# A change to a kernel

A Trainium2 kernel in raw Bass. Each change is traced through the code before it is run; then its result is given, and at the end why.

## The kernel

This version passes the check below. Parts that the changes do not touch are left out, as marked.

~~~python
from contextlib import ExitStack
import concourse.bass as bass
from concourse import mybir
P = 128
ALU = mybir.AluOpType
ACT = mybir.ActivationFunctionType
F32 = mybir.dt.float32
BF16 = mybir.dt.bfloat16
F16 = mybir.dt.float16
I32 = mybir.dt.int32
AX = mybir.AxisListType.X
RMAX = bass.bass_isa.ReduceOp.max
RADD = bass.bass_isa.ReduceOp.add
# ... lines 14 to 17 left out
GB = 4
SLOTS = 16
BPW = 3
TILES = 5
def gnn_program(nc, x, adj, weight, bias, node_w, edge_w, W1, out):
    N, D = x.shape
    NB = N // P
    NG = NB // GB
    assert NG % 2 == 0 and NG >= 4
    KD = D // P
    DY = D + 1
    DYP = DY + 3
# ... lines 30 to 33 left out
    KEY = 256
    BITS = N // KEY
    UNITS = 2
    UW = N // UNITS
    GT = GB * TILES
# ... lines 39 to 46 left out
    with ExitStack() as ctx:
        def sb(name, shape, dt=F32):
            return ctx.enter_context(nc.sbuf_tensor(name, shape, dt))
        def sem(name):
            return ctx.enter_context(nc.semaphore(name))
        bank = [ctx.enter_context(nc.psum_tensor(f"bank{i}", [P, CH], F32)) for i in range(8)]
        ident = sb("ident", [P, P])
        rhs_g = sb("rhs_g", [P, KD, DY])
# ... lines 55 to 57 left out
        eps_t = sb("eps_t", [P, 1])
        GXW = 3 * D // 2
        gx = sb("gx", [P, NB, GXW])
        gx_b = gx[:, :, :].rearrange("p b c -> p (b c)").bitcast(BF16).rearrange("p (b c) -> p b c", b=NB)
        x1 = gx[:, :, 0:D]
        logit = sb("logit", [P, NB])
        natt = sb("natt", [P, NB])
        alpha = sb("alpha", [P, NB])
        col = sb("col", [P, 24, NB])
# ... lines 67 to 77 left out
        fs = sb("fs", [P, 4, D])
        work = sb("work", [P, WORK])
        def arena(off, *shape, dt=F32):
            n = 1
            for s in shape:
# ... lines 83 to 87 left out
            if len(shape) == 2:
                v = v.rearrange("p (a b) -> p a b", a=shape[0])
            if len(shape) == 3:
                v = v.rearrange("p (a b c) -> p a b c", a=shape[0], b=shape[1])
            return v, off + words
        bar = sem("bar")
        bars = {}
        def barrier(eng):
            n = bars.get(eng, 0) + 1
# ... lines 97 to 107 stand in the diff
                    g = 2 * j + k
                    body((g + 3, 1 - k), (g + 2, k), (g + 1, 1 - k), (g, k))
            for n in range(3 + (NG - 3) // 2 * 2, NG + 3):
                step(n)
        grp = lambda g: bass.ds(g * GB, GB) if not isinstance(g, int) else slice(g * GB, g * GB + GB)
        at = lambda b, n=1: bass.ds(b, n) if not isinstance(b, int) else slice(b, b + n)
        class Front:
            def __init__(self, t):
# ... lines 116 to 125 left out
        f0 = Front("f0")
# ... lines 127 to 140 left out
        def front_std(a, f, g):
            a.wait_ge(f.var, g + 1)
            a.activation(std[:, :], mv[:, :, 1], ACT.Sqrt, bias=eps_t[:, 0:1])
# ... lines 144 to 181 left out
        s_ewTc = sem("s_ewTc")
        s_eet = sem("s_eet")
        s_hi = sem("s_hi")
        s_rest = sem("s_rest")
        s_mid = sem("s_mid")
        s_restfree = sem("s_restfree")
        s_th = [sem("s_th0"), sem("s_th1")]
# ... lines 189 to 194 stand in the diff
        em, o = arena(o, N)
        ad, o = arena(o, N)
        pt, o = arena(o, 2, CH)
        stg, o = arena(o, D)
        gT, o = arena(o, KD, P)
        xr, o = arena(o, D)
        ag, o = arena(o, D)
        agT, o = arena(o, KD, P)
        sc, o = arena(o, 8)
        assert o <= WORK, o
        A = {n: sem("ga_" + n) for n in (
            "hn", "staged", "stage_free", "setT", "setTc", "adj", "x", "done", "gT", "gTc", "scores",
            "masked", "max", "exp", "weights", "pt", "ptc", "agg", "aggc", "aggT", "aggTc", "proj")}
        def ga_sp(e):
            e.dma_start(hn, th_r).then_inc(A["hn"], 16)
            with e.Fori(0, NB) as i:
                e.wait_ge(A["done"], i + 1)
                e.dma_start(ad, adj[bass.ds(i * P, P), :]).then_inc(A["adj"], 16)
                e.dma_start(xr, x[bass.ds(i * P, P), :]).then_inc(A["x"], 16)
            e.wait_ge(A["done"], NB + 1)
        def ga_dve(d):
            d.sem_inc(A["done"], 1)
            d.sem_inc(A["masked"], 2)
            d.wait_ge(A["hn"], 16)
            with d.Fori(0, NB) as t:
                d.wait_ge(A["stage_free"], t + 1)
                d.tensor_copy(stg, hn[:, bass.ds(t, 1), :])
                d.drain().then_inc(A["staged"], 1)
            with d.Fori(0, NB) as i:
                d.wait_ge(A["adj"], 16 * (i + 1))
# ... lines 225 to 242 left out
                d.tensor_tensor(sc[:, 4:5], sc[:, 3:4], natt[:, bass.ds(i, 1)], ALU.mult)
                d.drain()
                d.wait_ge(A["proj"], i + 1)
                d.scalar_tensor_tensor(x1[:, bass.ds(i, 1), :], bank[7][:, 0:D], sc[:, 4:5], xr, ALU.mult, ALU.add)
                d.drain().then_inc(A["done"], 1)
        def ga_pe(t):
            t.sem_inc(A["stage_free"], 1)
            with t.Fori(0, NB) as i:
                t.wait_ge(A["staged"], i + 1)
# ... lines 252 to 255 left out
                t.sem_inc(A["setT"], 1)
            t.wait_ge(A["setTc"], NB + 1)
            with t.Fori(0, NB) as i:
                for r in range(KD):
                    for c in range(KD):
                        last = t.matmul(bank[2][:, r * P:(r + 1) * P], rhs_g[:, c, r * P:(r + 1) * P],
                                        hnT[:, c, bass.ds(i * P, P)], start=(c == 0), stop=(c == KD - 1))
# ... lines 263 to 271 left out
                def add_chunk(c):
                    t.wait_ge(A["ptc"], NCH * i + c + 1)
                    for q in range(TPC):
                        n = c * TPC + q
                        last = t.matmul(bank[5][:, 0:D], pt[:, c % 2, q * P:(q + 1) * P], hn[:, n, :],
                                        start=(n == 0), stop=(n == NB - 1))
# ... lines 278 to 295 left out
        def ga_act(a):
            a.sem_inc(A["setTc"], 1)
            with a.Fori(0, NB) as t:
                a.wait_ge(A["setT"], t + 1)
                for c in range(KD):
                    a.activation(hnT[:, c, bass.ds(t * P, P)], bank[2][:, c * P:(c + 1) * P], ACT.Copy)
                a.drain().then_inc(A["setTc"], 1)
            with a.Fori(0, NB) as i:
                a.wait_ge(A["gT"], i + 1)
                a.activation(gT.rearrange("p a b -> p (a b)"), bank[2][:, 0:D], ACT.Copy).then_inc(A["gTc"], 1)
                a.wait_ge(A["max"], i + 1)
                a.activation(em, em, ACT.Exp, bias=sc[:, 1:2], accum_out=sc[:, 2:3]).then_inc(A["exp"], 1)
                for c in range(NCH):
                    a.wait_ge(A["pt"], NCH * i + c + 1)
                    a.activation(pt[:, c % 2, :], bank[3 + c % 2][:, :], ACT.Copy).then_inc(A["ptc"], 1)
                a.wait_ge(A["agg"], i + 1)
                a.activation(ag, bank[5][:, 0:D], ACT.Copy).then_inc(A["aggc"], 1)
                a.wait_ge(A["aggT"], i + 1)
                a.activation(agT.rearrange("p a b -> p (a b)"), bank[6][:, 0:D], ACT.Copy).then_inc(A["aggTc"], 1)
        adu, o = arena(0, 2, UNITS, UW)
        abf, o = arena(o, UNITS, UW, dt=BF16)
        gat, o = arena(o, 2 * GT, D)
        gat = gat.rearrange("p (k n) d -> p k n d", k=2)
        wid, o = arena(o, BITS, P, dt=BF16)
        idb, o = arena(o, P, dt=BF16)
        iokb, o = arena(o, KEY, dt=BF16)
        upper, o = arena(o, P, dt=BF16)
        iow, o = arena(o, EW, dt=F16)
        iok, o = arena(o, KEY)
        posc, o = arena(o, TILES)
        t16, o = arena(o, 2, GB, SLOTS)
        ia, o = arena(o, GB, SLOTS)
        ib, o = arena(o, GB, SLOTS)
        wf, o = arena(o, GB, SLOTS)
        cf, o = arena(o, GB, SLOTS)
        tp, o = arena(o, GB, SLOTS)
        r1, o = arena(o, GB, SLOTS)
        e48, o = arena(o, GB, BPW * SLOTS)
        s16, o = arena(o, GB, SLOTS)
        nv, o = arena(o, 2, GB)
        nvb, o = arena(o, GB, dt=BF16)
        cnt, o = arena(o, 2, GB, UNITS)
        ends, o = arena(o, 2, GB)
        vt, o = arena(o, GB, 2 * SLOTS + 2, dt=F16)
        oh, o = arena(o, 2 * GT, SLOTS)
        oh = oh.rearrange("p (k n) s -> p k n s", k=2)
        rr, o = arena(o, GT)
        jt, o = arena(o, GT, SLOTS)
# ... lines 344 to 346 left out
        es, o = arena(o, GB, SLOTS)
        sm, o = arena(o, 6, GB)
        pr, o = arena(o, GB, SLOTS)
        e3, o = arena(o, GT, 4, dt=BF16)
        m3, o = arena(o, GB, 4, dt=BF16)
        pe_, o = arena(o, GT)
        ot, o = arena(o, GT, P, dt=BF16)
        otp, o = arena(o, GT, P)
        am1, o = arena(o, GB, EW, dt=BF16)
        assert o <= WORK, o
        xr2 = xs
# ... lines 358 to 364 stand in the diff
        zeros = low[:, GT * 3 * SLOTS:GT * 3 * SLOTS + GB * SLOTS]
        junk = fs[:, :, :]
        idx = sb("idx", [P, NB * TILES], I32)
        first_e = sb("first_e", [P, NB])
        last_e = sb("last_e", [P, NB])
        bad = sb("bad", [P, NB])
        badc = sb("badc", [P, 2])
        ddum = sb("ddum", [P, 1])
# ... lines 373 to 375 left out
        L = {n: sem("fa_" + n) for n in (
            "conv",
            "pack",
            "key",
# ... lines 380 to 398 left out
            "otp",
# ... lines 400 to 403 left out
            "x1",
            "flag1")}
        L["adj"] = [[sem(f"fa_adj{n}{h}") for h in range(UNITS)] for n in range(2)]
        L["gat"] = [[sem(f"fa_gat{k}{b}") for b in range(GB)] for k in range(2)]
        def fast_constants(p):
            p.iota(iow, pattern=[[1, EW]], base=0, channel_multiplier=0, allow_small_or_imprecise_dtypes=True)
            p.iota(iok, pattern=[[1, KEY]], base=0, channel_multiplier=0, allow_small_or_imprecise_dtypes=True)
            p.drain()
            p.iota(posc, pattern=[[P, TILES]], base=0, channel_multiplier=1, allow_small_or_imprecise_dtypes=True)
            p.memset(wid, 0.0)
            p.tensor_copy(idb, ident[:, :])
            p.tensor_copy(iokb, iok)
            p.memset(upper, 1.0)
            p.memset(bad[:, :], 0.0)
            p.drain()
            for m in range(BITS):
                p.affine_select(out=wid[:, m, :], in_=wid[:, m, :], compare_op=ALU.not_equal, fill=float(KEY << m),
# ... lines 421 to 447 stand in the diff
                        g, k = at_
                        if b == 0:
                            a.wait_ge(L["otp"], g + 1)
                        a.wait_ge(L["ott"], GB * g + b + 1)
                        a.activation(ot[:, b * TILES:(b + 1) * TILES, :],
                                     t6b[:, 0:EW].rearrange("p (q n) -> p q n", q=TILES),
                                     ACT.Copy).then_inc(L["otc"], 1)
                def aggregate(b):
                    if ag_:
# ... lines 457 to 459 left out
                        a.activation(aT[:, b % 2, :, :].rearrange("p c n -> p (c n)"), bank[4 + b % 2][:, 0:D],
                                     ACT.Copy).then_inc(L["aggc"], 1)
                if ls and not at_:
                    a.wait_ge(s_negmax, 1)
                    a.activation(natt[:, :], logit[:, :], ACT.Exp, bias=cs(1)[:, 1:2], accum_out=cs(0)[:, 2:3])
                    a.drain().then_inc(s_exp, 1)
                for b in (0, 1):
# ... lines 467 to 473 stand in the diff
                if at_:
                    g, k = at_
                    a.wait_ge(L["smax"], g + 1)
                    for b in range(GB):
                        a.activation(pr[:, b, :], es[:, b, :], ACT.Exp, bias=sm[:, 1, b:b + 1],
                                     accum_out=sm[:, 2, b:b + 1])
                    a.drain().then_inc(L["den"], 1)
                conv(0, ahead)
                conv(1, ahead)
                if at_:
                    a.wait_ge(L["less"], g + 1)
                    a.activation(pe_, ee[:, 1, :], ACT.Exp).then_inc(L["pexp"], 1)
                    a.wait_ge(L["agg"], GB * g + 2 * GB)
                    a.wait_ge(L["pexp"], g + 1)
# ... lines 488 to 494 stand in the diff
                    g, k = ls
                    p.wait_ge(L["agg"], GB * g + 2)
                    p.wait_ge(L["idx"], g + 1)
                    p.sem_inc(s_go, 1)
                    for n in range(GT):
                        if n == GT // 2:
                            p.wait_ge(L["agg"], GB * g + GB)
                            p.sem_inc(s_go, 1)
                        p.indirect_dma_start(gat[:, k, n, :], None, table_h,
                                             bass.IndirectOffsetOnAxis(ix[:, k, n:n + 1], 0)) \
                            .then_inc(L["gat"][k][n // TILES], 16)
                    p.wait_ge(L["x1"], GB * g + GB)
                    p.dma_start(xr2[:, k, :, :], x_r[:, grp(g), :]).then_inc(L["x"], 16)
                    p.wait_ge(L["x"], 16 * (g + 1))
# ... lines 509 to 515 stand in the diff
            p.partition_all_reduce(badc[:, 1:2], badc[:, 0:1], P, RMAX)
            p.drain()
            p.tensor_copy(flag[:, :], badc[:, 1:2])
            p.drain()
        def general_if(eng, general=None, fast=None):
            f = eng.value_load(flag[0:1, 0:1], min_val=0, max_val=1)
            with eng.If(f > 0):
                if general:
                    general(eng)
                eng.nop()
            with eng.Else():
                if fast:
                    fast(eng)
# ... lines 529 to 552 stand in the diff
                    g, k = ag_
                    t.wait_ge(L["aggc"], GB * g + b + 1)
                    if b == 0:
                        t.wait_ge(L["x1"], GB * g + 2 * GB)
                    if b == 2 and at_:
                        t.wait_ge(L["otc"], GB * at_[0] + GB + 1)
                    for c in range(KD):
                        last = t.matmul(bank[7 - b // 2][:, b % 2 * D:(b % 2 + 1) * D], aT[:, b % 2, c, :], w0[:, c, :],
                                        start=(c == 0), stop=(c == KD - 1))
                    last.then_inc(L["proj"], 1)
                def ott(b):
                    if at_:
                        g, k = at_
                        if b == 0 and not ag_:
                            t.wait_ge(s_restfree, NG + 2)
                        if b == 0:
                            t.wait_ge(L["x1"], GB * g + GB)
                        t.wait_ge(L["otc"], GB * g + b + 1)
                        for q in range(TILES):
                            last = t.transpose(t6b[:, q * P:(q + 1) * P], am[:, k, b, q * P:(q + 1) * P], idb)
                        last.then_inc(L["ott"], 1)
                def aggregate(b, c):
                    if ag_:
                        g, k = ag_
                        if b == 0:
                            t.wait_ge(L["otp"], g + 2)
# ... lines 579 to 584 left out
                        for q in range(TILES):
                            n = b * TILES + q
                            last = t.matmul(bank[4 + b % 2][:, c * P:(c + 1) * P],
                                            gat[:, k, n, c * P:(c + 1) * P], otp[:, n, :],
# ... lines 589 to 591 left out
                if ls:
                    t.wait_ge(L["nv"], ls[0] + 1)
                    t.matmul(bank[2][:, 0:GB], upper, nvb, start=True, stop=True).then_inc(L["start"], 1)
                if ag_ and not (isinstance(ag_[0], int) and ag_[0] == 0):
# ... lines 596 to 600 left out
                if not at_:
                    pack(0)
                    pack(1)
                if ls:
                    g, k = ls
# ... lines 606 to 615 left out
                if at_:
                    pack(0)
                proj(1)
                if at_:
                    pack(1)
                if at_ and ag_:
                    t.wait_ge(L["aggc"], GB * ag_[0] + 2)
                def exp_g(first, last_):
                    if at_:
                        g, k = at_
                        for p in range(first, last_):
                            if p >= 3:
                                t.wait_ge(L["dot"], GT * g + 2 * (p - 3) + 2)
                            elif p == 0 and ls:
                                t.wait_ge(L["idx"], ls[0] + 1)
# ... lines 631 to 639 left out
                pack(2)
                pack(3)
                exp_g(GT // 4, GT // 4 + 2)
                pack(4)
                pack(5)
                exp_g(GT // 4 + 2, GT // 2)
                pack(6)
                pack(7)
                if at_:
# ... lines 649 to 651 left out
                    t.matmul(bank[2][:, 0:GB * SLOTS], ot[:, 0, :], zeros, start=True, stop=False)
                    for q in range(TILES):
                        for b in range(GB):
                            n = b * TILES + q
                            for v in range(3):
                                last = t.matmul(bank[2][:, b * SLOTS:(b + 1) * SLOTS], ot[:, n, :], oe[:, n, v, :],
# ... lines 658 to 660 left out
                    for c in range(KD):
                        aggregate(b, c)
                proj(2)
                proj(3)
                if at_:
                    t.wait_ge(L["m3"], g + 1)
                    for n in range(GT):
                        last = t.matmul(bank[3][:, n * 4:n * 4 + 3], am[:, k, n // TILES, n % TILES * P:
# ... lines 669 to 696 stand in the diff
                    d.scalar_tensor_tensor(es, pr, -1e30, es_sums, ALU.mult, ALU.add)
                then(d, d.tensor_copy(ti, t16[:, k, :, :]))
                if at_:
                    d.tensor_reduce(sm[:, 0, :], es, AX, ALU.max)
                then(d, d.tensor_scalar(ti, ti, KEY - 1, None, ALU.bitwise_and))
                if at_:
                    d.tensor_scalar(sm[:, 1, :], sm[:, 0, :], -1.0, None, ALU.mult)
                    d.tensor_copy(m3[:, :, 0], sm[:, 0, :])
# ... lines 705 to 710 left out
                then(d, d.tensor_tensor(wf, t16[:, k, :, :], cf, ALU.subtract))
# ... lines 712 to 717 left out
                for v in range(BPW):
                    if v + 1 < BPW:
                        d.tensor_tensor(r1, (wf, r1)[v > 0], tp, ALU.subtract)
                    then(d, d.tensor_tensor(e48[:, :, v * SLOTS:(v + 1) * SLOTS], tp, cf, ALU.add))
# ... lines 722 to 726 left out
                for b in range(GB):
                    d.match_replace(e48[:, b, :], s16[:, b, 0:8], e48[:, b, :], -1.0)
# ... lines 729 to 732 left out
                d.tensor_scalar(wf, s16, float(KEY), None, ALU.is_ge)
                d.tensor_scalar(tw, s16.bitcast(I32), 23, None, ALU.logical_shift_right)
                d.tensor_reduce(alpha[:, grp(g)], cnt[:, k, :, :], AX, ALU.add)
                then(d, d.tensor_copy(ti, s16))
                d.tensor_reduce(nv[:, k, :], wf, AX, ALU.add)
                then(d, d.tensor_scalar(ti, ti, KEY - 1, None, ALU.bitwise_and))
                d.tensor_copy(nvb, nv[:, k, :])
                d.drain().then_inc(L["nv"], 1)
                d.tensor_tensor(sm[:, 5, :], alpha[:, grp(g)], nv[:, k, :], ALU.not_equal)
# ... lines 742 to 747 stand in the diff
                d.tensor_copy(vt[:, :, 2 * SLOTS:2 * SLOTS + 1].rearrange("p b o -> p (b o)"), ends[:, 0, :])
                d.tensor_copy(first_e[:, grp(g)], ends[:, 0, :])
                then(d, d.tensor_tensor(ends[:, 1, :], ends[:, 0, :], nv[:, k, :], ALU.add))
                d.tensor_copy(last_e[:, grp(g)], ends[:, 1, :])
                d.scalar_tensor_tensor(bad[:, grp(g)], ends[:, 1, :], float(EW), sm[:, 5, :], ALU.is_gt, ALU.max)
                for b in range(GB):
                    d.tensor_scalar(am1[:, b, :], iow, ends[:, 1, b:b + 1], None, ALU.is_lt)
# ... lines 755 to 758 left out
                for v in range(2):
# ... lines 760 to 762 left out
                    d.tensor_tensor(rr[:, half].rearrange("p (b q) -> p b q", q=TILES), bc(posc, [P, 2, TILES], 1),
                                    sel[:, :, 32].rearrange("p (b q) -> p b q", q=TILES), ALU.subtract)
                    d.tensor_copy(jt[:, half, :], sel[:, :, SLOTS:2 * SLOTS])
                d.drain()
                for v in range(2):
                    half = slice(v * GT // 2, (v + 1) * GT // 2)
                    sel = bank[2 + v][:, 0:33 * GT // 2].rearrange("p (n s) -> p n s", s=33)
                    d.scalar_tensor_tensor(jt[:, half, :], sel[:, :, 0:SLOTS], float(KEY), jt[:, half, :], ALU.mult,
                                           ALU.add)
                then(d, d.tensor_tensor(oh[:, k, :, :], bc(iok[:, 0:SLOTS], [P, GT, SLOTS], 1),
                                        bc(rr, [P, GT, SLOTS], 2), ALU.is_equal))
# ... lines 774 to 777 left out
                d.tensor_copy(idx[:, bass.ds(g * GT, GT) if not isinstance(g, int) else slice(g * GT, g * GT + GT)],
                              ix[:, k, :])
            def dots(g, k, first, last):
                for p in range(first, last):
                    for n in (2 * p, 2 * p + 1):
# ... lines 783 to 787 left out
                        d.tensor_tensor_reduce(out=junk[:, n % 4, :], in0=gat[:, k, n, :],
                                               in1=bank[EB[p % 3]][:, n % 2 * D:(n % 2 + 1) * D],
                                               scale=1.0, scalar=0.0, op0=ALU.mult, op1=ALU.add,
                                               accum_out=ee[:, 0, n:n + 1]).then_inc(L["dot"], 1)
            def by_slot(g, k):
                d.drain()
                e, r = ee[:, 0, :], ee[:, 1, :]
                then(d, d.tensor_copy(e3[:, :, 0], e))
                d.tensor_tensor(pr, bc(iok[:, 0:SLOTS], [P, GB, SLOTS], 1),
                                bc(nv[:, k, :], [P, GB, SLOTS], 2), ALU.is_ge)
                then(d, d.tensor_tensor(r, e, e3[:, :, 0], ALU.subtract))
                then(d, d.tensor_copy(e3[:, :, 1], r))
                then(d, d.tensor_tensor(e3[:, :, 2], r, e3[:, :, 1], ALU.subtract))
# ... lines 801 to 807 stand in the diff
                then(d, d.tensor_reduce(sm[:, 0, :], es, AX, ALU.max))
                d.tensor_scalar(sm[:, 1, :], sm[:, 0, :], -1.0, None, ALU.mult)
                then(d, d.tensor_copy(m3[:, :, 0], sm[:, 0, :]))
                d.drain().then_inc(L["smax"], 1)
                then(d, d.tensor_tensor(sm[:, 4, :], sm[:, 0, :], m3[:, :, 0], ALU.subtract))
                then(d, d.tensor_copy(m3[:, :, 1], sm[:, 4, :]))
                d.tensor_tensor(m3[:, :, 2], sm[:, 4, :], m3[:, :, 1], ALU.subtract)
                d.drain().then_inc(L["m3"], 1)
            def weights(g, k):
# ... lines 817 to 826 left out
                d.tensor_tensor(otp[:, 0:BY_DVE, :], ot[:, 0:BY_DVE, :],
                                bc(pe_[:, 0:BY_DVE], [P, BY_DVE, P], 2), ALU.mult)
                d.drain().then_inc(L["otp"], 1)
            def new_x(g, k, b):
                d.wait_ge(L["xb"], g + 1)
                d.wait_ge(L["proj"], GB * g + b // 2 * 2 + 4)
                d.scalar_tensor_tensor(x1[:, at(g * GB + b), :],
                                       bank[7 - b // 2][:, b % 2 * D:(b % 2 + 1) * D], sm[:, 3, b:b + 1],
                                       xr2[:, k, b, :], ALU.mult, ALU.add).then_inc(L["x1"], 1)
            def body(wd, ls, at_, ag_):
                if ls and not at_:
# ... lines 838 to 840 left out
                if ls and not at_:
                    for k in (0, 1):
                        d.wait_ge(s_th[k], 16 * NG // 2)
                if ls:
                    edges(*ls)
                if at_ and not ag_:
                    d.wait_ge(s_all, 2)
                    d.reciprocal(cs(1)[:, 3:4], cs(1)[:, 2:3])
                    d.drain()
                    d.tensor_scalar(natt[:, :], natt[:, :], cs(1)[:, 3:4], None, ALU.mult)
                if ag_:
                    new_x(*ag_, 0)
                    new_x(*ag_, 1)
# ... lines 854 to 867 stand in the diff
                    new_x(*ag_, 2)
# ... lines 869 to 875 stand in the diff
        mx, o = arena(0, NB, D)
        ys, o = arena(o, NB, DYP)
        ys = ys.rearrange("p (g b) d -> p g b d", g=NG)
        sq, o = arena(o, GB, D)
        assert o <= WORK, o
        s_sq = sem("s_sq")
        s_sq1 = sem("s_sq1")
# ... lines 883 to 893 left out
        def answer(a, o_, i_, func, then_func=None):
# ... lines 895 to 898 left out
            if then_func is not None:
                a.activation(tab[:, :], eps_t[:, :], then_func)
# ... lines 901 to 944 left out
        nom, nom_end = arena(0, NB, DY)
        yr, o = arena(nom_end, NB, DYP)
        ad2, o = arena(o, N)
        at2, o = arena(o, 2, CH)
        assert o <= WORK, o
        M = {n: sem("gm_" + n) for n in ("y", "adj", "adj_used", "t", "tc", "nom", "nomc", "alpha")}
        def gm_sp(e):
            e.dma_start(yr, ty_r).then_inc(M["y"], 16)
            with e.Fori(0, NB) as i:
                e.wait_ge(M["t"], NCH * (i + 1))
                e.wait_ge(M["alpha"], i + 1)
                e.dma_start(ad2, adj[bass.ds(i * P, P), :]).then_inc(M["adj"], 16)
        def gm_pe(t):
            t.sem_inc(M["t"], NCH)
            t.wait_ge(M["y"], 16)
            with t.Fori(0, NB) as i:
                t.wait_ge(M["adj"], 16 * (i + 1))
                t.wait_ge(M["nomc"], i + 1)
                def add_chunk(c):
                    t.wait_ge(M["tc"], NCH * i + c + 1)
                    for q in range(TPC):
                        n = c * TPC + q
                        last = t.matmul(bank[5][:, 0:DY], at2[:, c % 2, q * P:(q + 1) * P], yr[:, n, 0:DY],
                                        start=(n == 0), stop=(n == NB - 1))
# ... lines 969 to 978 left out
        def gm_act(a):
            a.sem_inc(M["nomc"], 1)
            with a.Fori(0, NB) as i:
                for c in range(NCH):
                    a.wait_ge(M["t"], NCH * (i + 1) + c + 1)
                    a.activation(at2[:, c % 2, :], bank[3 + c % 2][:, :], ACT.Copy).then_inc(M["tc"], 1)
                a.wait_ge(M["nom"], i + 1)
                a.activation(nom[:, bass.ds(i, 1), :], bank[5][:, 0:DY], ACT.Copy)
                a.drain().then_inc(M["nomc"], 1)
        def gm_dve(d):
            d.sem_inc(M["alpha"], 1)
            with d.Fori(0, NB) as i:
                d.wait_ge(M["adj"], 16 * (i + 1))
                d.tensor_reduce(alpha[:, bass.ds(i, 1)], ad2, AX, ALU.add).then_inc(M["alpha"], 1)
            d.wait_ge(M["nomc"], NB + 1)
            with d.Fori(0, NB) as i:
                squares(d, i)
                d.drain()
        def squares(d, n):
            v = nom[:, at(n), 0:D]
            d.scalar_tensor_tensor(fs[:, 0, :], v, 0.0, v, ALU.max, ALU.mult, accum_out=SP[:, at(n)])
            d.scalar_tensor_tensor(fs[:, 1, :], v, 0.0, v, ALU.min, ALU.mult, accum_out=SN[:, at(n)])
        assert nom_end <= WORK
# ... lines 1002 to 1011 left out
        assert o <= WORK, o
# ... lines 1013 to 1022 left out
        def fm_pool(p):
# ... lines 1024 to 1026 left out
            with p.Fori(0, NG // 2) as j:
                for k in (0, 1):
# ... lines 1029 to 1031 left out
                    p.sem_inc(s_go, 1)
                    for n in range(GT):
                        p.indirect_dma_start(gt2[:, k, n, :], None, table_y,
                                             bass.IndirectOffsetOnAxis(ix2[:, k, n:n + 1], 0)) \
                            .then_inc(F["gat"][k][n // TILES], 16)
        def fm_dve(d):
            d.sem_inc(F["m"], 2)
            d.wait_ge(F["const"], 1)
            def group(g, k, squared):
                d.wait_ge(F["nom"], GB * g + GB)
                d.tensor_copy(ix2[:, k, :], idx[:, bass.ds(g * GT, GT) if not isinstance(g, int)
# ... lines 1043 to 1056 left out
            with d.Fori(0, NG // 2 - 1) as j:
                for k in (0, 1):
                    group(2 * j + 2 + k, k, True)
            for b in range(GB):
                n = NB - GB + b
# ... lines 1062 to 1064 left out
        def fm_pe(t):
            t.sem_inc(F["t"], 2)
            t.sem_inc(F["nom"], 2 * GB)
            t.wait_ge(F["const"], 1)
            with t.Fori(0, NG // 2) as j:
                for k in (0, 1):
                    g = 2 * j + k
                    for b in range(GB):
# ... lines 1073 to 1081 left out
                        for q in range(TILES):
                            last = t.matmul(bank[4 + b % 2][:, 0:DY], otf[:, b % 2, q, :],
                                            gt2[:, k, b * TILES + q, 0:DY], start=(q == 0), stop=(q == TILES - 1))
                        last.then_inc(F["nom"], 1)
        def fm_act(a):
            a.sem_inc(F["tc"], 2)
            a.sem_inc(F["nomc"], 2)
            with a.Fori(0, NG // 2) as j:
                for k in (0, 1):
                    g = 2 * j + k
                    for b in range(GB):
                        a.wait_ge(F["t"], GB * g + b + 3)
                        a.wait_ge(F["nom"], GB * g + 2 * GB + b - 1)
                        a.activation(otf[:, b % 2, :, :],
                                     bank[6 + b % 2][:, :].bitcast(BF16)[:, 0:EW].rearrange("p (q n) -> p q n", q=TILES),
                                     ACT.Copy).then_inc(F["tc"], 1)
                        a.wait_ge(F["nom"], GB * g + 2 * GB + b + 1)
                        a.activation(nom[:, at(g * GB + b), :], bank[4 + b % 2][:, 0:DY], ACT.Copy)
# ... lines 1100 to 1146 left out
        def midpoint_act(a):
            a.activation(tab[:, :], eps_t[:, :], ACT.Sqrt)
# ... lines 1149 to 1163 left out
        def _(e):
            def load(g, k):
                e.wait_ge(f0.x_used, g + 1)
                e.dma_start(xs[:, k, :, :], x_r[:, grp(g), :]).then_inc(f0.x_in[k], 16)
            load(0, 0)
            e.dma_start(ew, edge_w.rearrange("(c p) d -> p c d", p=P)).then_inc(s_w, 16)
            e.dma_start(nw, node_w.rearrange("(c p) d -> p (c d)", p=P), allow_slow_non_contiguous=True).then_inc(s_w, 16)
            load(1, 1)
# ... lines 1172 to 1189 stand in the diff
            barrier(e)
            for g in range(NG):
                e.wait_ge(s_ys[g % 2], g // 2 + 1)
                e.dma_start(ty_r[:, grp(g), :], ys[:, g, :, :]).then_inc(s_tyo, 16)
            e.wait_ge(s_tyo, 16 * NG)
            barrier(e)
            general_if(e, gm_sp)
            barrier(e)
            for g in range(NG):
                e.wait_ge(s_o, GB * (g + 1))
                e.dma_start(out_r[:, grp(g), :], x1[:, grp(g), :]).then_inc(s_out, 16)
            e.wait_ge(s_out, 16 * NG)
        @block.gpsimd
        def _(p):
            p.memset(ident[:, :], 0.0)
            p.memset(eps_t[:, :], LN_EPS)
# ... lines 1206 to 1222 left out
            p.sem_inc(s_restfree, 2)
            with p.Fori(0, NG // 2) as j:
# ... lines 1225 to 1233 left out
            for k in (0, 1):
                p.wait_ge(s_th[k], 16 * NG // 2)
            p.wait_ge(f0.x_used, NG + 2)
# ... lines 1237 to 1247 left out
        def _(a):
            a.sem_inc(f0.x_used, 2)
            a.wait_ge(s_ident, 1)
            def first(st, nm, tr, pd):
                def hi(b):
                    if pd:
                        g, k = pd
                        a.wait_ge(f0.prod, GB * (g + 2) + b + 1)
                        a.activation(gx_b[:, at(g * GB + b), 0:D], bank[2 + b][:, 0:D], ACT.Copy).then_inc(s_hi, 1)
                hi(0)
                if nm:
                    g, k = nm
                    if not isinstance(g, int) or g >= 2:
                        a.wait_ge(s_th[k], 8 * (g - k))
                    front_norm(a, f0, xs[:, k, :, :], g, k)
                    a.drain().then_inc(f0.x_used, 1)
                hi(1)
                if st:
                    front_std(a, f0, st[0])
                hi(2)
                hi(3)
                if pd:
                    g, k = pd
                    for b in (0, 1):
# ... lines 1272 to 1278 stand in the diff
            barrier(a)
            def second(st, nm, tr, pd):
                def mx_out(b):
                    if pd:
                        g, k = pd
                        a.wait_ge(f1.prod, GB * (g + 2) + b + 1)
                        a.activation(mx[:, at(g * GB + b), :], bank[2 + b][:, 0:D], ACT.Copy)
                        a.activation(fs[:, b % 2, :], bank[2 + b][:, 0:D], ACT.Square,
                                     accum_out=S2[:, at(g * GB + b)])
# ... lines 1288 to 1290 left out
                if nm:
                    g, k = nm
                    if not isinstance(g, int) or g >= 2:
                        a.wait_ge(s_sq1, g - 1)
                    front_norm(a, f1, x1[:, grp(g), :], g, k)
# ... lines 1296 to 1300 left out
                if pd:
                    a.sem_inc(f1.prod_used, 1)
            a.sem_inc(f1.prod_used, 1)
            staged(a, second)
# ... lines 1305 to 1308 left out
            for g in range(0, NG, 2):
                for b in range(GB):
                    n = g * GB + b
                    a.activation(ys[:, g, b, 0:D], mx[:, n, :], ACT.Copy, scale=GR[:, n:n + 1])
                a.activation(ys[:, g, :, D], GM1[:, g * GB:g * GB + GB], ACT.Copy)
# ... lines 1314 to 1319 left out
            for n in range(NB):
                a.activation(nom[:, n, 0:D], nom[:, n, 0:D], ACT.Relu, scale=F3[:, n:n + 1]).then_inc(s_us, 1)
        @block.tensor
        def _(t):
            for f in (f0, f1):
                t.sem_inc(f.t, 2 * GB)
                t.sem_inc(f.prod, 2 * GB)
# ... lines 1327 to 1337 left out
                                    start=(c == 0), stop=(c == KD - 1))
            last.then_inc(s_eet, 1)
            t.wait_ge(s_eet, 2)
            def front_pe(f, rhs, n):
                def steps(st, nm, tr, pd):
                    if tr:
                        front_transpose(t, f, *tr)
# ... lines 1345 to 1351 stand in the diff
            fast_pe(t)
            barrier(t)
            general_if(t, ga_pe)
            barrier(t)
            staged(t, front_pe(f1, w1, D))
            barrier(t)
            general_if(t, gm_pe, fm_pe)
            barrier(t)
        @block.vector
        def _(d):
            for f in (f0, f1):
                d.sem_inc(f.hT, 1)
            d.sem_inc(f0.prod_used, 1)
            def first(st, nm, tr, pd):
                def rest(b):
                    if pd:
# ... lines 1368 to 1373 left out
                        d.tensor_copy(logit[:, at(g * GB + b)], bank[2 + b][:, D:DY])
                if tr:
                    front_hT(d, f0, *tr)
                if nm:
                    front_scale(d, f0, nm[0])
                rest(0)
                if st:
                    g, k = st
                    d.wait_ge(f0.x_in[k], 8 * (g - k) + 16)
                    front_stats(d, f0, xs[:, k, :, :], g)
# ... lines 1384 to 1386 left out
                if pd:
                    d.drain().then_inc(f0.prod_used, 1)
                if nm and not tr:
                    d.wait_ge(s_ewT, 1)
                    d.tensor_copy(ewT.rearrange("p a b -> p (a b)"), bank[6][:, :])
                    d.drain().then_inc(s_ewTc, 1)
                    d.wait_ge(s_eet, 1)
# ... lines 1394 to 1400 stand in the diff
            barrier(d)
            general_if(d, ga_dve)
            barrier(d)
            def second(st, nm, tr, pd):
                if tr:
                    front_hT(d, f1, *tr)
                if nm:
                    front_scale(d, f1, nm[0])
                if st:
                    front_stats(d, f1, x1[:, grp(st[0]), :], st[0])
                if tr:
                    g, k = tr
                    for b in range(GB):
                        d.tensor_tensor_reduce(out=sq[:, b, :], in0=hs[:, k, b, :], in1=hs[:, k, b, :], scale=1.0,
                                               scalar=0.0, op0=ALU.mult, op1=ALU.add,
                                               accum_out=S1g[:, k, b:b + 1])
# ... lines 1417 to 1419 left out
            staged(d, second)
# ... lines 1421 to 1424 left out
            for g in range(1, NG, 2):
# ... lines 1426 to 1435 left out
            for n in range(NB):
                d.wait_ge(s_us, n + 1)
                d.tensor_tensor(x1[:, n, :], nom[:, n, 0:D], x1[:, n, :], ALU.add).then_inc(s_o, 1)
_INS = ['x', 'adj', 'L0_gnn_weight', 'L0_gnn_bias', 'L0_gnn_node_w', 'L0_gnn_edge_w', 'L1_gnn_W']
def kernel(**inputs):
# ... lines 1441 to 1445 left out
    for name in _INS:
        a = np.ascontiguousarray(inputs[name])
        arrays[f"in_{name}"] = a
        args.append(nc.dram_tensor(f"in_{name}", a.shape, mybir.dt.from_np(a.dtype), kind="ExternalInput").ap())
    out = nc.dram_tensor("out_0", inputs['x'].shape, F32, kind="ExternalOutput").ap()
    gnn_program(nc, *args, out)
    return run_bass_kernel_spmd(nc, [arrays], core_ids=[0]).results[0]["out_0"]
~~~

## The check

Each version is built for the chip and then run in the instruction-level simulator with its race detector on. The run must end, and the outputs must be finite and agree with the reference within bounds. A version can fail by a data race, a semaphore race, a deadlock, NaN or inf, wrong values, a read of memory that it has not written, or a refusal by the build. The simulator fills memory that was never written with NaN and refuses most reads of bytes that still belong to an earlier tile. The race detector takes semaphore waits and drains, with what follows from them, as order. Queue order serves between TensorE's matmuls and transposes, except in the row-tile case below; on another engine it does not order a compute instruction's write after an earlier compute instruction's read, whatever the distance. It also counts as data races, when nothing orders them, two engines on one PSUM bank and 32-partition quadrant, reads included; two matmuls from different row tiles of one tiling mode into one bank and quadrant; and two Pool instructions in which different Q7 cores both read or both write the same 16 partitions, the cores being counted from each operand's start partition. A wait on an engine's compute instruction covers its earlier compute instructions. Most reads of SBUF or PSUM bytes last written under another tensor's name are refused, padding included.

## Change 1, to the kernel above

~~~diff
--- before.py
+++ after.py
@@ -97,11 +97,17 @@
             bars[eng] = n
             eng.drain().then_inc(bar, 1)
             eng.wait_ge(bar, 5 * n)
-        def staged(eng, body):
+        def staged(eng, body, begun=0, rolled=True, beside=None):
             def step(n):
                 stage = lambda d: (n - d, (n - d) % 2) if 0 <= n - d < NG else None
                 body(stage(0), stage(1), stage(2), stage(3))
-            for n in range(3):
+                if beside:
+                    beside(n)
+            if not rolled:
+                for n in range(begun, NG + 3):
+                    step(n)
+                return
+            for n in range(begun, 3):
                 step(n)
             with eng.Fori(0, (NG - 3) // 2) as j:
                 for k in (0, 1):
@@ -189,6 +195,7 @@
         s_red = sem("s_red")
         s_all = sem("s_all")
         s_negmax = sem("s_negmax")
+        s_const = sem("s_const")
         s_exp = sem("s_exp")
         hn, o = arena(0, NB, D)
         hnT, o = arena(o, KD, N)
@@ -358,7 +365,8 @@
         flat = front[:, :, :].rearrange("p a n -> p (a n)")
         am = flat[:, 2 * GB * D:2 * GB * D + GB * EW].bitcast(BF16).rearrange("p (k b e) -> p k b e", k=2, b=GB)
         spare = flat[:, 2 * GB * D + GB * EW:]
-        key = spare[:, 0:2 * KEY].rearrange("p (a b) -> p a b", a=2)
+        assert KEY == D
+        key = fs[:, 0:2, :]
         aT = spare[:, 2 * KEY:2 * KEY + 2 * D].rearrange("p (k c n) -> p k c n", k=2, c=KD)
         low = spare[:, 2 * KEY + 2 * D:].bitcast(BF16)
         oe = low[:, 0:GT * 3 * SLOTS].rearrange("p (n q s) -> p n q s", q=3, s=SLOTS)
@@ -421,27 +429,45 @@
                                 base=0, pattern=[[-1, P]], channel_multiplier=1)
             p.affine_select(out=upper, in_=upper, compare_op=ALU.is_gt, fill=0.0, base=0, pattern=[[1, P]],
                             channel_multiplier=-1)
-            p.drain()
+            p.drain().then_inc(s_const, 1)
+        def load_block(e, n, k, halves=range(UNITS)):
+            for h in halves:
+                if isinstance(n, int) and n < 2:
+                    e.dma_start(adu[:, k, h, :], adj[n * P:(n + 1) * P, h * UW:(h + 1) * UW]).then_inc(L["adj"][k][h], 16)
+                else:
+                    e.wait_ge(L["conv"], UNITS * (n - 2) + h + 1)
+                    e.dma_start(adu[:, k, h, :], adj[bass.ds(n * P, P), h * UW:(h + 1) * UW]).then_inc(L["adj"][k][h], 16)
+        EARLY = GB + 2
+        def early_half(e, v):
+            n = 2 + v // UNITS
+            load_block(e, n, n % 2, (v % UNITS,))
         def fast_load(e):
-            with e.Fori(0, (NB - 2) // 2) as j:
+            with e.Fori(0, (NB - EARLY) // 2) as j:
                 for n in range(2):
-                    for h in range(UNITS):
-                        e.wait_ge(L["conv"], 2 * UNITS * j + UNITS * n + h + 1)
-                        e.dma_start(adu[:, n, h, :], adj[bass.ds((2 * j + 2 + n) * P, P), h * UW:(h + 1) * UW]) \
-                            .then_inc(L["adj"][n][h], 16)
+                    load_block(e, 2 * j + EARLY + n, n)
+        def unit_conv(a, g, k, u):
+            b, h = u // UNITS, u % UNITS
+            a.wait_ge(L["adj"][b % 2][h], 16 * (2 * g + b // 2 + 1))
+            a.wait_ge(L["pack"], UNITS * GB * g + UNITS * b + h + 1)
+            a.activation(abf[:, h, :], adu[:, b % 2, h, :], ACT.Copy,
+                         accum_out=cnt[:, k, b, h:h + 1]).then_inc(L["conv"], 1)
+        def early_act(a):
+            def beside(n):
+                if n >= 3:
+                    unit_conv(a, 0, 0, n - 3)
+                if n == NG + 2:
+                    unit_conv(a, 1, 1, 0)
+                    unit_conv(a, 1, 1, 1)
+            return beside
         def fast_act(a):
             a.sem_inc(L["otc"], 1)
             def body(wd, ls, at_, ag_):
                 def conv(u, group):
                     if group:
                         g, k = group
-                        b, h = u // UNITS, u % UNITS
                         if u == 0 and not (isinstance(g, int) and g < 2):
                             a.wait_ge(L["nv"], g - 1)
-                        a.wait_ge(L["adj"][b % 2][h], 16 * (2 * g + b // 2 + 1))
-                        a.wait_ge(L["pack"], UNITS * GB * g + UNITS * b + h + 1)
-                        a.activation(abf[:, h, :], adu[:, b % 2, h, :], ACT.Copy,
-                                     accum_out=cnt[:, k, b, h:h + 1]).then_inc(L["conv"], 1)
+                        unit_conv(a, g, k, u)
                 ahead = (wd[0] + 1, 1 - wd[1]) if wd and not (isinstance(wd[0], int) and wd[0] + 1 >= NG) else None
                 def ott(b):
                     if at_:
@@ -467,7 +493,7 @@
                     ott(2 * b)
                     ott(2 * b + 1)
                     aggregate(b)
-                for u in range(2 if ls else 0, UNITS * GB):
+                for u in range(2, UNITS * GB):
                     conv(u, wd)
                 for b in (2, 3):
                     aggregate(b)
@@ -488,7 +514,7 @@
                     for n in range(BY_DVE, GT):
                         last = a.activation(otp[:, n, :], ot[:, n, :], ACT.Copy, scale=pe_[:, n:n + 1])
                     last.then_inc(L["otp_act"], 1)
-            staged(a, body)
+            staged(a, body, 1)
         def fast_pool(p):
             def body(wd, ls, at_, ag_):
                 if ls:
@@ -509,7 +535,7 @@
                     for b in range(GB):
                         p.tensor_tensor(xr2[:, k, b, :], xr2[:, k, b, :], bias_bc[:, :], ALU.add)
                     p.drain().then_inc(L["xb"], 1)
-            staged(p, body)
+            staged(p, body, 1)
         ix = ixf.bitcast(I32)
         def fast_flag(p):
             p.wait_ge(L["flag1"], 1)
@@ -529,24 +555,32 @@
                 eng.nop()
         BY_DVE = GT - 10
         EB = (3, 4, 5)
+        def unit_pack(t, g, u, banks):
+            b, h = u // UNITS, u % UNITS
+            into = bank[banks[b % 2]]
+            if h == 0:
+                t.wait_ge(L["key"], GB * g + b + 1)
+                t.matmul(into[:, 0:KEY], idb, iokb, start=True, stop=False)
+            t.wait_ge(L["conv"], UNITS * GB * g + UNITS * b + h + 1)
+            for m in range(BITS // UNITS):
+                mm = h * BITS // UNITS + m
+                last = t.matmul(into[:, 0:KEY], wid[:, mm, :], abf[:, h, m * KEY:(m + 1) * KEY],
+                                start=False, stop=(mm == BITS - 1))
+            last.then_inc(L["pack"], 1)
+        def early_pe(t):
+            t.wait_ge(s_const, 1)
+            t.sem_inc(L["pack"], UNITS)
+            def beside(n):
+                if n >= 3:
+                    unit_pack(t, 0, n - 3, (6, 7))
+            return beside
         def fast_pe(t):
-            t.sem_inc(L["pack"], UNITS)
             t.sem_inc(L["agg"], 2 * GB)
             t.sem_inc(L["proj"], 2)
             def body(wd, ls, at_, ag_):
                 def pack(u):
                     if wd:
-                        g, k = wd
-                        b, h = u // UNITS, u % UNITS
-                        if h == 0:
-                            t.wait_ge(L["key"], GB * g + b + 1)
-                            t.matmul(bank[b % 2][:, 0:KEY], idb, iokb, start=True, stop=False)
-                        t.wait_ge(L["conv"], UNITS * GB * g + UNITS * b + h + 1)
-                        for m in range(BITS // UNITS):
-                            mm = h * BITS // UNITS + m
-                            last = t.matmul(bank[b % 2][:, 0:KEY], wid[:, mm, :], abf[:, h, m * KEY:(m + 1) * KEY],
-                                            start=False, stop=(mm == BITS - 1))
-                        last.then_inc(L["pack"], 1)
+                        unit_pack(t, wd[0], u, (0, 1))
                 def proj(b):
                     if not ag_:
                         return
@@ -669,28 +703,32 @@
                                                                         (n % TILES + 1) * P],
                                         m3[:, n // TILES, 0:3], start=True, stop=True)
                     last.then_inc(L["mx"], 1)
-            staged(t, body)
-        def fast_dve(d):
-            d.memset(zeros, 0.0)
-            d.drain().then_inc(L["key"], 2)
-            d.sem_inc(L["otp"], 1)
-            d.sem_inc(L["x1"], 2 * GB)
-            bc = lambda v, shape, axis: v.unsqueeze(axis).broadcast_to(shape)
-            def keys(g, k, pair):
-                bs = (2 * pair, 2 * pair + 1)
-                d.wait_ge(L["pack"], UNITS * GB * g + UNITS * (2 * pair + 2) + UNITS)
-                d.tensor_copy(ddum[:, :], eps_t[:, :])
-                for b in bs:
-                    d.max(t16[:, k, b, 0:8], bank[b % 2][:, 0:KEY])
-                d.drain()
-                for b in bs:
-                    d.match_replace(key[:, b % 2, :], t16[:, k, b, 0:8], bank[b % 2][:, 0:KEY], -1.0) \
-                        .then_inc(L["key"], 1)
-                d.drain()
-                for b in bs:
-                    d.max(t16[:, k, b, 8:16], key[:, b % 2, :])
-                d.drain()
-            def edge_list(g, k, at_):
+            staged(t, body, 1)
+        def keys(d, g, k, pair, banks):
+            bs = (2 * pair, 2 * pair + 1)
+            d.wait_ge(L["pack"], UNITS * GB * g + UNITS * (2 * pair + 2) + UNITS)
+            d.tensor_copy(ddum[:, :], eps_t[:, :])
+            for b in bs:
+                d.max(t16[:, k, b, 0:8], bank[banks[b % 2]][:, 0:KEY])
+            d.drain()
+            for b in bs:
+                d.match_replace(key[:, b % 2, :], t16[:, k, b, 0:8], bank[banks[b % 2]][:, 0:KEY], -1.0) \
+                    .then_inc(L["key"], 1)
+            d.drain()
+            for b in bs:
+                d.max(t16[:, k, b, 8:16], key[:, b % 2, :])
+            d.drain()
+        es_sums = bank[2][:, 0:GB * SLOTS].rearrange("p (b s) -> p b s", s=SLOTS)
+        def early_dve(d):
+            d.sem_inc(L["key"], 2)
+            def beside(n):
+                if n == 6:
+                    keys(d, 0, 0, 0, (6, 7))
+                if n == NG + 2:
+                    keys(d, 0, 0, 1, (6, 7))
+                    edge_list(d, 0, 0, None)
+            return beside
+        def edge_list(d, g, k, at_):
                 ti, tw = ia.bitcast(I32), ib.bitcast(I32)
                 if at_:
                     d.wait_ge(L["es"], at_[0] + 1)
@@ -742,6 +780,12 @@
                 d.tensor_scalar(vt[:, :, 0:SLOTS], tw, EXP, None, ALU.subtract)
                 d.tensor_copy(vt[:, :, SLOTS:2 * SLOTS], ti)
                 d.drain()
+        def fast_dve(d):
+            d.memset(zeros, 0.0)
+            d.drain()
+            d.sem_inc(L["otp"], 1)
+            d.sem_inc(L["x1"], 2 * GB)
+            bc = lambda v, shape, axis: v.unsqueeze(axis).broadcast_to(shape)
             def edges(g, k):
                 d.wait_ge(L["start"], g + 1)
                 then(d, d.tensor_copy(ends[:, 0, :], bank[2][:, 0:GB]))
@@ -801,7 +845,6 @@
                 d.tensor_tensor(oe, bc(oh[:, k, :, :], [P, GT, 3, SLOTS], 2),
                                 bc(e3[:, :, 0:3], [P, GT, 3, SLOTS], 3), ALU.mult)
                 d.drain().then_inc(L["ohe"], 1)
-            es_sums = bank[2][:, 0:GB * SLOTS].rearrange("p (b s) -> p b s", s=SLOTS)
             def row_max(g, k):
                 d.wait_ge(L["es"], g + 1)
                 then(d, d.scalar_tensor_tensor(es, pr, -1e30, es_sums, ALU.mult, ALU.add))
@@ -854,14 +897,14 @@
                 if at_:
                     dots(*at_, 0, GT // 4)
                 if wd:
-                    keys(*wd, 0)
+                    keys(d, *wd, 0, (0, 1))
                 if at_:
                     dots(*at_, GT // 4, GT // 2)
                     by_slot(*at_)
                 if wd:
-                    keys(*wd, 1)
+                    keys(d, *wd, 1, (0, 1))
                 if wd:
-                    edge_list(*wd, at_)
+                    edge_list(d, *wd, at_)
                 elif at_:
                     row_max(*at_)
                 if ag_:
@@ -869,7 +912,7 @@
                     new_x(*ag_, 3)
                 if at_:
                     weights(*at_)
-            staged(d, body)
+            staged(d, body, 1)
             d.drain()
             then(d, d.tensor_reduce(badc[:, 0:1], bad[:, :], AX, ALU.max))
             d.drain().then_inc(L["flag1"], 1)
@@ -1172,18 +1215,19 @@
             e.dma_start(w0[:, :, :], weight.rearrange("(c p) d -> p c d", p=P)).then_inc(s_w2, 16)
             e.dma_start(w1[:, :, :], W1.rearrange("(c p) d -> p c d", p=P)).then_inc(s_w2, 16)
             e.dma_start(bias_bc[:, :], bias.rearrange("(a d) -> a d", a=1).broadcast_to([P, D])).then_inc(s_w2, 16)
-            for n in range(2):
-                for h in range(UNITS):
-                    e.dma_start(adu[:, n, h, :], adj[n * P:(n + 1) * P, h * UW:(h + 1) * UW]).then_inc(L["adj"][n][h], 16)
+            load_block(e, 0, 0)
+            load_block(e, 1, 1)
             def store(g, k):
                 e.wait_ge(f0.h, GB * (g + 1))
                 e.dma_start(th_r[:, grp(g), :], hs[:, k, :, :]).then_inc(s_th[k], 16)
-            with e.Fori(0, (NG - 2) // 2) as j:
-                for k in (0, 1):
-                    store(2 * j + k, k)
-                    load(2 * j + k + 2, k)
-            store(NG - 2, 0)
-            store(NG - 1, 1)
+            for g in range(NG):
+                store(g, g % 2)
+                if g + 2 < NG:
+                    load(g + 2, g % 2)
+                if g >= 2:
+                    early_half(e, g - 2)
+            for v in range(NG - 2, UNITS * (EARLY - 2)):
+                early_half(e, v)
             fast_load(e)
             barrier(e)
             general_if(e, ga_sp)
@@ -1272,7 +1316,7 @@
                         a.wait_ge(s_rest, GB * g + b + 1)
                         a.activation(gx_b[:, at(g * GB + b), D:2 * D], res[:, k, b, :], ACT.Copy)
                     a.drain().then_inc(s_mid, 1)
-            staged(a, first)
+            staged(a, first, rolled=False, beside=early_act(a))
             fast_act(a)
             barrier(a)
             general_if(a, ga_act)
@@ -1345,7 +1389,7 @@
                     if pd:
                         front_product(t, f, rhs, n, *pd)
                 return steps
-            staged(t, front_pe(f0, rhs_g, DY))
+            staged(t, front_pe(f0, rhs_g, DY), rolled=False, beside=early_pe(t))
             t.wait_ge(s_hi, NB)
             t.wait_ge(f0.prod_used, NG + 1)
             t.wait_ge(s_w2, 48)
@@ -1394,7 +1438,7 @@
                     d.tensor_copy(rhs_g[:, :, 0:D], bank[7][:, :].rearrange("p (a b) -> p a b", a=KD))
                     d.tensor_copy(rhs_g[:, :, D], nw)
                     d.drain().then_inc(s_eet, 1)
-            staged(d, first)
+            staged(d, first, rolled=False, beside=early_dve(d))
             d.tensor_reduce(cs(0)[:, 0:1], logit[:, :], AX, ALU.max)
             d.drain().then_inc(s_red, 1)
             fast_dve(d)
~~~

### Trace

1. Diff by hunk.
 - `staged` gains `begun`, `rolled`, `beside`.
 - New semaphore `s_const`, incremented by Pool's final drain in `fast_constants`.
 - `key` moves from `spare` to `fs[:, 0:2, :]`.
 - New `load_block`, `early_half`, `unit_conv`, `early_act`; `fast_load` starts at block `EARLY` = 6.
 - ACT's group-0 conversions and the first two of group 1 move beside the front. PE's group-0 packing does too, into banks 6 and 7. DVE's `keys` and `edge_list` for group 0 follow.
 - The fast pipelines start at step 1.
 - The `L["key"]` and `L["pack"]` seeds move; `es_sums`, `keys` and `edge_list` move out of `fast_dve`.
 - SP's store loop is unrolled with early half loads between.

2. What size does the schedule assume? `beside` handles unit `n - 3` for n from 3 to NG+2, which is NG units. Group 0 has UNITS*GB = 8, so NG must be 8 (N = 4096, NB = 32, BITS = 16). The shape is not printed. However, BITS = 16 makes `KEY << m` end at 2^23, which fits exact fp32 sums, and `n == 6` is kept apart from `n == NG + 2` = 10. NG = 8 is taken.

3. Does the ACT/PE exchange progress? Seeds are pack = 2 and key = 2. At n=3, `unit_conv(0,0,0)` waits adj[0][0] ≥ 16 and pack ≥ 1, then makes conv 1. PE unit 0 waits key ≥ 1 and conv ≥ 1, then makes pack 3. At n=5, conv unit 2 waits pack ≥ 3, which is unit 0 finishing with `abf[:, 0]`. At n=6, PE unit 3 gives pack 6, and DVE's `keys` waits for 2*2+2 = 6. It raises key to 4. Unit 4 at n=7 needs key ≥ 3 and unit 6 at n=9 needs 4. At n=10, unit 7 gives pack 10; the second `keys` waits 8+2 = 10 and makes key 6. The counts close.

4. ACT's extra calls at n=10: `unit_conv(1,1,0)` waits adj[0][0] ≥ 16*3 = 48 and pack ≥ 9; unit 1 waits adj[0][1] ≥ 48 and pack ≥ 10. Blocks 0, 2 and 4 fill slot 0. PE's unit 7 needs conv ≥ 8 only, made before ACT blocks. No cycle appears here.

5. Could SP block? `early_half(v)` gives n = 2 + v//2. v=0 waits conv ≥ 1, made by ACT at n=3. It stands after `store(2)` and `load(4, 0)`, so group 4's load is already issued. At g=3, v=1 needs conv 2 (n=4), after `load(5)`. At g=5, `load(7)` precedes v=3, which needs conv 4 (n=6). At g=7, v=5 needs conv 6 (n=8). The tail takes v=6 and 7, needing conv 7 and 8. ACT's demand for block 4 is v=4 and 5, needing conv 5 and 6 only. `fast_load` covers 13 pairs, blocks 6 to 31, with waits of conv ≥ 2*(n-2)+h+1; block 6 waits for 9, the first half of block 4. That continues the old sequence exactly.

6. Does DVE's wait at n=6 stop a front step that PE or ACT needs first? It stands after the whole DVE body of step 6. PE unit 3 and ACT unit 3 stand after their step-6 bodies, whose shown waits for DVE work are for work of step 6 or earlier. The hidden front helpers are not guessed at.

7. Is `s_const` reachable? PE waits for it before `staged`. The call of `fast_constants` is in a left-out Pool line. If it came after Pool's front loop, PE would wait for a loop depending on PE. The loop is followed by waits for `s_th` and `x_used`, which suit `fast_pool`. The old PE had no direct wait on constants, yet passed; an early call ahead of `p.sem_inc(s_restfree, 2)` fits that. No printed line shows a cycle.

8. Banks 6 and 7: setup uses them through `ewT ... bank[6]` and `rhs_g ... bank[7]`, both read by DVE before its `s_eet` increment. PE's `t.wait_ge(s_eet, 2)` precedes `staged`. Products use banks 2 to 5. The transpose banks are left out; two blocks of bank width hold GB*D = 1024 columns, so 0 and 1 are plausible. When fast work reuses 6 and 7, from step 2 on, has DVE finished? PE's step-1 unit for b=1 of group 1 waits key ≥ 4+1+1 = 6, which both `match_replace` reads of the second pair have satisfied. The bank is closed by that count.

9. `key` on `fs`: `junk` is the same storage, written by `dots`. In `body`, `dots` precedes `keys`, and `keys` has a drain before `match_replace` writes. It ends with a drain after the last `max` read, so the following `dots` is ordered. In the front, does someone else write `fs`? In `second`, ACT writes `fs[:, b % 2]` while the shared front helpers run, so those helpers are unlikely users; that ACT code comes after a barrier.

10. The removed key increment on the `zeros` drain: who now orders PE's read of `zeros`? The memset is drained, and the `L["start"]`-fed edges and the dot and `m3` increments, DVE products that PE later waits for, all follow that drain on DVE. The deciding wait next to the `zeros` matmul is among left-out lines, but PE has to wait there for `oe`, which DVE drains later.

11. Skipped step 0: with `ls`, `at_`, `ag_` absent it held conversions, packs, keys, `edge_list` and the ahead conversions, all replaced. Step 1 has wd=(1,1), ls=(0,0); ACT's `range(2, 8)` resumes at unit 2, and PE packs all eight units of group 1. `L["nv"]` reaches 1 from the early `edge_list`, meeting `ls[0] + 1`. Pool's body does nothing at step 0 in its shown parts.

12. Names: `edge_list` no longer sees `bc`, local to `fast_dve`. Its shown lines do not call it; some are left out. `es_sums` is defined before use, and `bank[2]` is read only when `at_` is set. `cnt` is written before pack, so `alpha` reads complete data. Early writes land in `work` (abf, t16, e48, vt); whether a front buffer aliases them is not printed, though adu was already loaded during the front.

13. Weighing: every semaphore sum closes, and the buffers moved are those that would have clashed. The riskiest new access is packing into banks 6 and 7 beside the front; `t.wait_ge(s_eet, 2)` and key ≥ 6 close its two ends. The residual risk lies in hidden aliasing, or a late constants call giving a deadlock. The forecast is a pass.

Verdict before the run: it passes the check (chance of passing: 79 in 100).

### Result

The version passed the check. It also gave the right result on a Trainium2 chip.

## Why change 1 passed

A near version deadlocked:

~~~text
DeadlockException: Deadlock detected!
simulate(): machine quiescent with 26 timeline(s) still parked — deadlock:
  core 0 I-1323: parked on SemWait { wait: SyncWait { sync_type: semaphore, id: 104, ant_name: Some("f0_var"), wait_mode: sem_ge_imm, wait_value: Some(7), wait_reg: None }, receive_overhead_ns: 8 }
  core 0 I-2871: parked on SemWait { wait: SyncWait { sync_type: semaphore, id: 163, ant_name: Some("fa_conv"), wait_mode: sem_ge_imm, wait_value: Some(4), wait_reg: None }, receive_overhead_ns: 29 }
[cut]
~~~

From that version to this one:

~~~diff
--- before.py
+++ after.py
@@ -431,6 +431,6 @@
                             channel_multiplier=-1)
             p.drain().then_inc(s_const, 1)
-        def load_block(e, n, k):
-            for h in range(UNITS):
+        def load_block(e, n, k, halves=range(UNITS)):
+            for h in halves:
                 if isinstance(n, int) and n < 2:
                     e.dma_start(adu[:, k, h, :], adj[n * P:(n + 1) * P, h * UW:(h + 1) * UW]).then_inc(L["adj"][k][h], 16)
@@ -439,4 +439,7 @@
                     e.dma_start(adu[:, k, h, :], adj[bass.ds(n * P, P), h * UW:(h + 1) * UW]).then_inc(L["adj"][k][h], 16)
         EARLY = GB + 2
+        def early_half(e, v):
+            n = 2 + v // UNITS
+            load_block(e, n, n % 2, (v % UNITS,))
         def fast_load(e):
             with e.Fori(0, (NB - EARLY) // 2) as j:
@@ -1222,6 +1225,8 @@
                 if g + 2 < NG:
                     load(g + 2, g % 2)
-                if 2 <= g < 2 + EARLY - 2:
-                    load_block(e, g, g % 2)
+                if g >= 2:
+                    early_half(e, g - 2)
+            for v in range(NG - 2, UNITS * (EARLY - 2)):
+                early_half(e, v)
             fast_load(e)
             barrier(e)
~~~

The likeliest place to break was SP's queue: x loads for the front now share it with adjacency loads that wait on ACT's conversions.

In the near version, `load_block(e, g, g % 2)` loaded both halves of a block in each of the trips g = 2 to 5. At g = 3 its second half waits `UNITS * (n - 2) + h + 1` = 4. The message shows an instruction parked on `fa_conv` at 4; SP's half and PE's `unit_pack` of unit 3 both wait for that value, and the printed part does not say which one it is. Conversion 4 is unit 3, which `beside` runs at n = 6, after step 6's body. That body's `front_std` for group 6 waits `f.var` at g + 1 = 7, the parked `f0_var` wait. Group 6's statistics need `load(6, 0)`, which SP issues only in trip g = 4, behind the blocked half. The cycle closes.

Here `early_half(e, g - 2)` asks for one half per trip. Trip g waits conv ≥ g - 1, made at n = g + 1, and a step n = g + 1 needs x group g + 1, where there is one, loaded in trip g - 1. At g = 3 the wait is conv ≥ 2, made at n = 4; conv 4 is asked for only at g = 5, after `load(7, 1)`. The last two halves follow all loads. The rule, from the code: a queue stops at its first unmet wait, so nothing behind it may feed that wait.

The trace in hindsight. The forecast was right, and step 5 decided it: it paired the halves' conv values with the steps that make them and, up to the last x load, with the loads already issued, which is the pairing that the near version breaks. Recounting steps 2 to 5, 8 and 11 gives the same values. Step 7 rested on an unseen call of `fast_constants`; steps 6, 8, 9, 10 and 12 leaned partly on left-out helper lines, transpose banks or buffer placement. The pass settles these doubts for the checker: no deadlock over `s_const`, no refused access in `fs`, `work` or banks 6 and 7, and no missing name in `edge_list`. NG = 8 was inferred; the wait for `f0_var` at 7 fits it.

To carry over. When loads that wait on a consumer are interleaved into a queue that also feeds that consumer's earlier stages, pair each wait value with the step that produces it and check that every load this step needs is issued ahead of the wait.
